# Graph layer: edge messages summed into node windows, with normalised updates

A Trainium2 kernel in raw Bass, and a series of changes to it. Each change is traced through the code, then its result is given.

The kernel first builds the DRAM tables `p_table` and `q_table` from node rows, and takes statistics over all edges in a first pass. The main path then walks 196 groups of 512 edges, four groups to a pass, with slot `j` of the buffers `w3q` and `hm` given to group `j` of a pass; the last group has two tiles instead of four. SP loads edge features into `xs` and `q_table` windows into `w3q`, and Pool gathers `p_table` rows into `ring`. PE forms the edge products in PSUM, DVE adds the gathered rows, ACT applies the ReLU, and PE's `window_sum` is added by DVE into `agg` and `gram`. Hand-placed semaphores such as `q_in`, `pre_summed`, `pre_added` and `win_summed` order all of it.

## The inputs

The reference program's inputs, by name, type and shape:

~~~text
x: float32 [6250, 96]
src: int32 [100000]
dst: int32 [100000]
edge_attr_4: float32 [100000, 4]
L0_gnn_W_node: float32 [96, 96]
L0_gnn_b_node: float32 [96]
L0_gnn_g_node: float32 [96]
L0_gnn_beta_node: float32 [96]
L0_gnn_W_edge: float32 [4, 96]
L0_gnn_b_edge: float32 [96]
L0_gnn_g_edge: float32 [96]
L0_gnn_beta_edge: float32 [96]
L0_gnn_W_msg: float32 [288, 96]
L0_gnn_b_msg: float32 [96]
L0_gnn_g_msg: float32 [96]
L0_gnn_beta_msg: float32 [96]
~~~

## The kernel

This version passes the check below. Parts that the changes do not touch are left out, as marked.

~~~python
import concourse.bass as bass
from concourse import mybir
from contextlib import ExitStack
N, E, C, EF = 6250, 100000, 96, 4
P = 128
TILE = P
TPG = 4
GROUP = TPG * TILE
NG = -(-E // GROUP)
NTILES = NG * TPG
LAST_EDGES = E - (NG - 1) * GROUP
LAST_TILES = -(-LAST_EDGES // TILE)
LAST_ROWS = LAST_EDGES - (LAST_TILES - 1) * TILE
EP = NG * GROUP
WIN = 96
NB = -(-(N + WIN) // P)
NP = NB * P
NQ = -(-NB // 4)
EPS = 1e-5
STACK = (("hi", "hi"), ("hi", "mid"), ("hi", "lo"), ("mid", "hi"), ("mid", "mid"), ("lo", "hi"))
EROWS = EF + 1
KROWS = len(STACK) * EROWS
TWIN = 30
REL_T, REL_G = KROWS, KROWS + 3
KX = KROWS + 6
ROWS, ROW_F = EP // 1024, 1024
ROW_LAST = E - (ROWS - 1) * ROW_F
SPLIT_F = EROWS * EP // P
BODY = 4
LOOPS = NG // BODY
RAW = 12
RING = 60
AHEAD = 3
IDX_W = NTILES
LN_CHUNK = 10
RAW_CHUNK = 2
NODE_CHUNK = -(-N // LOOPS)
GEN_WINS = -(-N // WIN)
M1 = C + 1
RAMP_AT = P
WN_AT = RAMP_AT + WIN
BM_AT = WN_AT + 4 * C
VEC_AT = BM_AT + C
HOT_AT = VEC_AT + 7
PACKED = HOT_AT + TWIN + WIN
P1_LOOPS = NG // 8
P1_TAIL = NG % 8 // 2
Q_LOOPS = 3
RAW_LOOPS = 3
P1_PEELED = Q_LOOPS + RAW_LOOPS
MLP_CHUNK = N // (P1_LOOPS + 1)
HW = WIN + C + 1
W_GATHER, W_SCALES, W_DIAG = (8, 4), 9, 2
def graph_layer(nc, x_rows, x_nodes, x_t, src_cols, dst_cols, dst_rows, row_bases, tile_bases, edge_rows, packed, w_edge,
                out_t):
    fp32, bf16, i32 = mybir.dt.float32, mybir.dt.bfloat16, mybir.dt.int32
    ALU, ACT, AX = mybir.AluOpType, mybir.ActivationFunctionType, mybir.AxisListType.X
    p_table = nc.dram_tensor("p_table", (NP, C), fp32, kind="Internal").ap()
    q_table = nc.dram_tensor("q_table", (NP, C), fp32, kind="Internal").ap()
    x_stack = nc.dram_tensor("x_stack", (KX, EP), bf16, kind="Internal").ap()
    with ExitStack() as ctx:
        def sb(name, shape, dt=fp32):
            return ctx.enter_context(nc.sbuf_tensor(name, shape, dt))
        def sem(name):
            return ctx.enter_context(nc.semaphore(name))
# ... lines 66 to 117 left out
        pa = ctx.enter_context(nc.psum_tensor("pa", [P, 2, 512], fp32))
        pb = ctx.enter_context(nc.psum_tensor("pb", [P, 2, 512], fp32))
        pc = ctx.enter_context(nc.psum_tensor("pc", [P, 2, 512], fp32))
        pd = ctx.enter_context(nc.psum_tensor("pd", [P, 2, 512], fp32))
        B_NODE, G_NODE, BT_NODE, G_EDGE, BT_EDGE, G_MSG, BT_MSG = range(7)
# ... lines 123 to 145 left out
        q_kept = sem("q_kept")
        q_stored = sem("q_stored")
        node_made = sem("node_made")
        node_relu = sem("node_relu")
        node_stat = sem("node_stat")
        split_step = sem("split_step")
        raw_done = [sem(f"raw_done{k}") for k in range(RAW // RAW_CHUNK)]
        agg_zeroed = sem("agg_zeroed")
        stack_stored = sem("stack_stored")
        we_ready = sem("we_ready")
        we_placed = sem("we_placed")
        bad_ready = sem("bad_ready")
        bad_counted = sem("bad_counted")
        flag_ready = sem("flag_ready")
        res_in = sem("res_in")
        sqrt_asked = sem("sqrt_asked")
        sqrt_done = sem("sqrt_done")
        shift_ready = sem("shift_ready")
        shift_made = sem("shift_made")
        p1_x = [sem(f"p1_x{k}") for k in range(4)]
        p1_lin = sem("p1_lin")
        p1_relu = sem("p1_relu")
        p1_stat = sem("p1_stat")
        main_ready = sem("main_ready")
        gather_done = [sem(f"gather_done{k}") for k in range(4)]
        gathered = sem("gathered")
        x_main = [sem(f"x_main{k}") for k in range(2)]
        q_in = [sem(f"q_in{k}") for k in range(4)]
        edge_lin = sem("edge_lin")
        edge_relu = sem("edge_relu")
        hot_lin = sem("hot_lin")
        hot_built = sem("hot_built")
        pre_summed = sem("pre_summed")
        pre_added = sem("pre_added")
        msg_relu = sem("msg_relu")
        win_summed = sem("win_summed")
        win_added = sem("win_added")
        gram_added = sem("gram_added")
        node_added = sem("node_added")
        gen_turn = sem("gen_turn")
        gen_x = sem("gen_x")
        gen_rows = sem("gen_rows")
        gen_claimed = sem("gen_claimed")
        gen_lin = sem("gen_lin")
        gen_relu = sem("gen_relu")
        gen_sum = sem("gen_sum")
        gen_dst = sem("gen_dst")
        gen_pre = sem("gen_pre")
        gen_msg = sem("gen_msg")
        gen_gram = sem("gen_gram")
        gen_hot = sem("gen_hot")
        gen_win = sem("gen_win")
        gen_step = sem("gen_step")
        messages_done = sem("messages_done")
        fold_ready = sem("fold_ready")
        fold_turned = sem("fold_turned")
# ... lines 202 to 205 left out
        N_LN = NB // LN_CHUNK
        N_RAW = RAW // RAW_CHUNK
        N_RAW_EARLY = N_RAW - Q_LOOPS
        def at(i, j):
            return i + j // BODY, j % BODY
        def num(i, j):
            return i * BODY + j
        def exists(i, j):
            return not isinstance(i, int) or 0 <= num(i, j) < NG
        def wait(eng, s, value):
            if not isinstance(value, int) or value > 0:
                eng.wait_ge(s, value)
        def tiles(i, j):
            return LAST_TILES if isinstance(i, int) and num(i, j) == NG - 1 else TPG
        def passes(eng, body):
            body(0)
            with eng.Fori(1, LOOPS - 1) as i:
                body(i)
            body(LOOPS - 1)
        assert MLP_CHUNK * (P1_LOOPS + 1) == N and NQ <= 4 * Q_LOOPS + 1
        assert RAW == 4 * RAW_LOOPS and N_RAW == N_RAW_EARLY + Q_LOOPS
        def p1_passes(eng, body, tail):
            for i in range(P1_PEELED):
                body(i)
            with eng.Fori(P1_PEELED, P1_LOOPS) as i:
                body(i)
            tail(P1_LOOPS)
        def p1_quads(i, k):
            if not isinstance(i, int) or i >= Q_LOOPS:
                return []
            u = 4 * i + k
            return [q for q in (u, u + 1) if q < NQ and (q == u or u == 4 * Q_LOOPS - 1)]
        def p1_raw_turn(i, k):
            return [NQ + 4 * (i - Q_LOOPS) + k] if isinstance(i, int) and Q_LOOPS <= i < P1_PEELED else []
        def p1_raw_table(i, k):
            return [q for t in p1_raw_turn(i, k) for q in (t - 1, t) if q >= NQ and (q < t or t == NQ + RAW - 1)]
        def p1_raw_ln(i):
            return [N_LN + N_RAW_EARLY + i] if isinstance(i, int) and i < Q_LOOPS else []
        def node_cols(i):
            return min(NODE_CHUNK, N - i * NODE_CHUNK) if isinstance(i, int) else NODE_CHUNK
        def quad(q):
            return min(4, NB - 4 * q) if q < NQ else TPG
        def rows_of(q):
            return zn[:, 4 * q:4 * q + quad(q), :] if q < NQ else raw[:, (q - NQ) * TPG:(q - NQ + 1) * TPG, :]
        def h_of(q):
            return h_t[:, 512 * q:512 * q + 128 * quad(q)] if q < NQ else hot_n[:, q % 2, :]
        def turned(q):
            return pb[0:C, q % 2, 0:128 * quad(q)] if q < NQ else pd[0:C, 1, :]
        def ln_blocks(c):
            if c < N_LN:
                return zn[:, c * LN_CHUNK:(c + 1) * LN_CHUNK, :], c * LN_CHUNK, LN_CHUNK
            k = (c - N_LN) * RAW_CHUNK * TPG
            return raw[:, k:k + RAW_CHUNK * TPG, :], NB + k, RAW_CHUNK * TPG
        def ln_quads(c):
            if c >= N_LN:
                return range(NQ + (c - N_LN) * RAW_CHUNK, NQ + (c - N_LN + 1) * RAW_CHUNK)
            return [q for q in range(NQ) if c * LN_CHUNK < 4 * q + quad(q) <= (c + 1) * LN_CHUNK]
        def ln_by_act(c):
            return LN_CHUNK // 2 if c < N_LN else 0
        def nodes(q):
            return min(512, N - 512 * q)
        def out_bank(q):
            return (pc, pb)[q % 4 // 2][0:C, q % 2, 0:nodes(q)]
        block = ctx.enter_context(nc.Block())
        @block.sync
        def _(sp):
            def stack_rows(k):
                rows = x_stack[k * EROWS:(k + 1) * EROWS, :].rearrange("r e -> (r e)")
                return rows.rearrange("(p f) -> p f", p=P)
            sp.dma_start(src_idx[:, 0:RAW * TPG], src_cols[:, 0:RAW * TPG]).then_inc(src_first, 16)
# ... lines 276 to 281 left out
            sp.dma_start(edge_f, edge_rows).then_inc(edge_in, 16)
            for q in range(NQ):
                sp.wait_ge(p_kept, q + 1)
                sp.dma_start(p_table[512 * q:512 * q + 128 * quad(q), :].rearrange("(b p) c -> p b c", p=P),
# ... lines 286 to 293 left out
            for k in range(6):
                sp.dma_start(x_stack[KROWS + k:KROWS + k + 1, :].rearrange("r (p f) -> p (r f)", p=ROWS),
                             rel_out[:, k, :]).then_inc(rel_stored, 16)
            def load_p1(i, units=4):
                for k in range(units):
                    u = i * 4 + k
                    wait(sp, p1_lin, u - 3)
                    sp.dma_start(xs[0:KROWS, k, :], x_stack[0:KROWS, bass.ts(u, 2 * GROUP)]).then_inc(p1_x[k], 16)
                if isinstance(i, int) and 0 < i <= Q_LOOPS:
                    for q in [q for j in range(4) for q in p1_quads(i - 1, j)]:
                        sp.wait_ge(q_kept, q + 1)
                        sp.dma_start(q_table[512 * q:512 * q + 128 * quad(q), :].rearrange("(b p) c -> p b c", p=P),
                                     rows_of(q)).then_inc(q_stored, 16)
            for i in range(P1_PEELED + 1):
                load_p1(i)
            with sp.Fori(P1_PEELED + 1, P1_LOOPS) as i:
                load_p1(i)
            load_p1(P1_LOOPS, P1_TAIL)
            sp.wait_ge(node_made, P1_LOOPS + 1)
            sp.wait_ge(zeroed, 1)
            sp.dma_start(agg[0:C, :].rearrange("c (a b) -> c a b", b=NP // 10),
                         zeros[0:C, :].unsqueeze(1).to_broadcast([C, 10, NP // 10])).then_inc(agg_zeroed, 16)
            sp.dma_start(agg[C:M1, :].rearrange("c (a b) -> c a b", b=NP // 16),
                         zeros[C:M1, 0:NP // 16].unsqueeze(1).to_broadcast([1, 16, NP // 16])).then_inc(agg_zeroed, 16)
            def load_res(i):
                wait(sp, node_added, i)
                n = node_cols(i)
                sp.dma_start(res[:, 0:n], x_t[:, bass.ds(i * NODE_CHUNK, n)]).then_inc(res_in, 16)
            sp.wait_ge(p1_lin, NG // 2)
            sp.wait_ge(q_stored, 16 * NQ)
            sp.wait_ge(rel_stored, 16 * 6)
            sp.wait_ge(main_ready, 1)
            sp.wait_ge(flag_ready, 1)
            outside = sp.value_load(flag[0:1, 0:1], min_val=0, max_val=2 * P)
            with sp.If(outside < 1):
                for g in range(NG):
                    i, j = at(0, g)
                    if g % 2 == 0:
                        wait(sp, hot_lin, g - 2)
                        sp.dma_start(xs[0:KX, j // 2, :], x_stack[:, g * GROUP:(g + 2) * GROUP]).then_inc(
                            x_main[j // 2], 16)
                        _, at_node = nc.values_load_multi_w_load_instructions(
                            bases[0:1, NG + g * TPG:NG + (g + 2) * TPG], [mybir.EngineType.SP], min_val=0,
                            max_val=N - 1,
                            skip_runtime_bounds_check_because="a node of an edge, below N by the kind of input")
                    wait(sp, pre_summed, g - 3)
                    for t in range(tiles(0, g)):
                        sp.dma_start(w3q[M1:M1 + TWIN, j, t, :],
                                     q_table[bass.ds(at_node[g % 2 * TPG + t], TWIN), :]).then_inc(q_in[j], 16)
                    if j == BODY - 1:
                        load_res(i)
            with sp.Else():
                with sp.Fori(0, NG) as g:
                    sp.wait_ge(gen_turn, g + 1)
                    sp.dma_start(xs[0:KX, 0, 0:GROUP], x_stack[:, bass.ds(g * GROUP, GROUP)]).then_inc(gen_x, 16)
                    sp.dma_start(gen_i[:, :], dst_cols[:, bass.ds(g * TPG, TPG)]).then_inc(gen_dst, 16)
                    sp.dma_start(src_idx[:, 0:TPG], src_cols[:, bass.ds(g * TPG, TPG)]).then_inc(gen_dst, 16)
                passes(sp, load_res)
            for q in range(NQ):
                sp.wait_ge(out_ready, q + 1)
                sp.dma_start(out_t[:, 512 * q:512 * q + nodes(q)], node_t[:, 512 * q:512 * q + nodes(q)]).then_inc(
                    out_stored, 16)
            sp.wait_ge(out_stored, 16 * NQ)
        @block.gpsimd
        def _(pool):
            def gather(g, table, done):
                for t in range(tiles(0, g)):
                    tile = g * TPG + t
                    row_gather(tile % (RING * TPG), table, src_idx[:, tile:tile + 1], done)
            def row_gather(tile, table, idx, done):
                nc.gpsimd.indirect_dma_start(
                    out=ring[:, tile * C:(tile + 1) * C], out_offset=None, in_=table,
                    in_offset=bass.IndirectOffsetOnAxis(ap=idx, axis=0)).then_inc(done, 16)
            pool.wait_ge(src_first, 16)
            for g in range(RAW):
                gather(g, x_rows, raw_done[g // RAW_CHUNK])
            pool.sem_inc(gathered, RAW)
            pool.wait_ge(src_in, 16)
            pool.wait_ge(p_stored, 16 * NQ)
            pool.wait_ge(flag_ready, 1)
            outside = pool.value_load(flag[0:1, 0:1], min_val=0, max_val=2 * P)
            with pool.If(outside < 1):
                for g in range(RAW, NG + AHEAD):
                    if g < NG:
                        if g == node_slot:
                            pool.wait_ge(q_stored, 16 * NQ)
                        if g == splits_slot:
                            pool.wait_ge(stack_stored, 16 * len(STACK))
                        wait(pool, pre_added, g + 1 - RING)
                        gather(g, p_table, gather_done[g % 4])
                    h = g - AHEAD
                    if h >= RAW:
                        pool.wait_ge(gather_done[h % 4], 64 * ((h - RAW) // 4) + 16 * tiles(0, h))
                        pool.sem_inc(gathered, 1)
            with pool.Else():
                pool.wait_ge(q_stored, 16 * NQ)
                pool.wait_ge(p_kept, NQ + RAW)
                with pool.Fori(0, NG) as g:
                    pool.wait_ge(gen_turn, g + 1)
                    pool.wait_ge(gen_dst, g * 32 + 32)
                    pool.sem_inc(gen_claimed, 1)
                    for t in range(TPG):
                        row_gather(t, p_table, src_idx[:, t:t + 1], gen_rows)
                        row_gather(TPG + t, q_table, gen_i[:, t:t + 1], gen_rows)
        @block.scalar
        def _(act):
# ... lines 400 to 403 left out
            act.dma_start(row_base[:, :], row_bases).then_inc(dst_in, 16)
            act.dma_start(bases[:, :], tile_bases).then_inc(dst_in, 16)
            def keep_h(q):
                act.wait_ge(z_turned, q + 1)
                nc.scalar.activation(h_of(q)[0:C, :], turned(q), ACT.Relu).then_inc(h_kept, 1)
            def keep_p(q):
                act.wait_ge(p_made, q + 1)
                nc.scalar.copy(rows_of(q).rearrange("p b c -> p (b c)"), pc[:, q % 2, 0:C * quad(q)]).then_inc(p_kept, 1)
            def split(s):
                act.wait_ge(split_step, 2 * s) if s else act.wait_ge(edge_in, 16)
                nc.scalar.copy(splits[:, s, :], edge_f).then_inc(split_step, 1)
            def keep_quads(c):
                for q in ln_quads(c):
                    keep_h(q)
                    if q > 0:
                        keep_p(q - 1)
                if q == NQ - 1:
                    keep_p(q)
            def ln_root(c):
                _, b0, n = ln_blocks(c)
                act.wait_ge(ln_var, c + 1)
                nc.scalar.sqrt(ln_w[:, 3, b0:b0 + n], ln_w[:, 2, b0:b0 + n]).then_inc(ln_sqrt, 1)
# ... lines 426 to 447 left out
            for k, (_, part) in enumerate(STACK):
                act.dma_start(we_stack[k * EROWS:(k + 1) * EROWS, 0:M1],
                              we_split[:, ("hi", "mid", "lo").index(part), :]).then_inc(we_placed, 16)
            act.wait_ge(p_stored, 16 * NQ)
            act.wait_ge(split_step, 5)
            def p1_unit(i, k):
                u = i * 4 + k
                act.wait_ge(p1_lin, u + 1)
                wait(act, p1_stat, u - 1)
                nc.scalar.activation(r_sb[0:C, k % 2, :], (pa, pb)[k % 2][0:C, :, :].rearrange("c a b -> c (a b)"),
                                     ACT.Relu).then_inc(p1_relu, 1)
# ... lines 459 to 469 left out
            def p1_body(i, units=4):
                for k in range(units):
                    p1_unit(i, k)
                act.wait_ge(node_made, i + 1)
                nc.scalar.activation(node_t[:, bass.ds(i * MLP_CHUNK, MLP_CHUNK)], pd[0:C, 0, 0:MLP_CHUNK], ACT.Relu,
                                     bias=vec[:, B_NODE:B_NODE + 1]).then_inc(node_relu, 1)
            p1_passes(act, p1_body, lambda i: p1_body(i, P1_TAIL))
            act.wait_ge(sqrt_asked, 1)
            nc.scalar.sqrt(sc[:, 4:6], sc[:, 2:4]).then_inc(sqrt_done, 1)
            act.wait_ge(flag_ready, 1)
            outside = act.value_load(flag[0:1, 0:1], min_val=0, max_val=2 * P)
            act.wait_ge(main_ready, 1)
            with act.If(outside < 1):
                def keep_edges(i, j):
                    i, j = at(i, j)
                    if not exists(i, j):
                        return
                    g, n = num(i, j), tiles(i, j) * TILE
                    act.wait_ge(edge_lin, g + 1)
                    wait(act, pre_summed, g - 1)
                    nc.scalar.activation(r_sb[:, j % 2, 0:n], pa[:, j % 2, 0:n], ACT.Relu).then_inc(edge_relu, 1)
                def keep_messages(i, j):
                    i, j = at(i, j)
                    if not exists(i, j):
                        return
                    g, n = num(i, j), tiles(i, j)
                    wait(act, win_summed, g - 3)
                    act.wait_ge(pre_added, g + 1)
                    nc.scalar.activation(hm[:, j, 0:n, WIN:WIN + C],
                                         pc[:, j % 2, 0:n * C].rearrange("p (t c) -> p t c", c=C),
                                         ACT.Relu).then_inc(msg_relu, 1)
                keep_edges(0, 0)
                keep_edges(0, 1)
                keep_messages(0, 0)
                def fast(i):
                    for j in range(BODY):
                        keep_edges(i, j + 2)
                        keep_messages(i, j + 1)
                passes(act, fast)
            with act.Else():
                with act.Fori(0, NG) as g:
                    act.wait_ge(gen_lin, g + 1)
                    nc.scalar.activation(r_sb[0:M1, 0, 0:GROUP], pa[0:M1, 0, :], ACT.Relu).then_inc(gen_relu, 1)
                    act.wait_ge(gen_pre, g + 1)
                    nc.scalar.activation(hm[:, 0, :, WIN:WIN + C],
                                         pc[:, 0, 0:TPG * C].rearrange("p (t c) -> p t c", c=C),
                                         ACT.Relu).then_inc(gen_msg, 1)
            act.wait_ge(sqrt_asked, 2)
            nc.scalar.sqrt(sc[:, 12:13], sc[:, 11:12]).then_inc(sqrt_done, 1)
        @block.tensor
        def _(pe):
            pe.wait_ge(consts_in, 16)
            def turn(q):
                chunk = max(c for c in range(N_LN + N_RAW) if q in ln_quads(c))
                pe.wait_ge(z_ready, chunk + 1)
                if ln_by_act(chunk):
                    pe.wait_ge(z_by_act, chunk + 1)
                wait(pe, h_kept, q - 1 if q < NQ else q)
                for b in range(quad(q)):
                    last = nc.tensor.transpose(turned(q)[:, 128 * b:128 * b + 128], rows_of(q)[:, b, :], ident[:, :])
                last.then_inc(z_turned, 1)
            def table(q, w, made):
                for b in range(quad(q)):
                    last = nc.tensor.matmul(pc[:, q % 2, C * b:C * b + C], h_of(q)[:, 128 * b:128 * b + 128], w[:, :],
                                            start=True, stop=True)
                last.then_inc(made, 1)
            turn(0)
            pe.wait_ge(h_zeroed, 16)
            for q in range(NQ):
                if q + 1 < NQ:
                    turn(q + 1)
                pe.wait_ge(h_kept, q + 1)
                wait(pe, p_kept, q - 1)
                table(q, w1, p_made)
                if q == NQ - 1:
                    pe.wait_ge(bad_ready, 1)
                    nc.tensor.matmul(pd[0:1, 0, 0:4], ones[:, :], bad[:, 4:8], start=True,
                                     stop=True).then_inc(bad_counted, 1)
            pe.wait_ge(p_kept, NQ)
            pe.wait_ge(we_placed, 16 * len(STACK))
            def p1_unit(i, k):
                u = i * 4 + k
                pe.wait_ge(p1_x[k], i * 16 + 16)
                wait(pe, p1_relu, u - 1)
                for half in range(2):
                    last = nc.tensor.matmul((pa, pb)[k % 2][0:M1, half, :], we_stack[:, 0:M1],
                                            xs[:, k, half * GROUP:(half + 1) * GROUP], start=True, stop=True)
                last.then_inc(p1_lin, 1)
                for q in p1_raw_turn(i, k):
                    turn(q)
                for q in p1_raw_table(i, k):
                    pe.wait_ge(h_kept, q + 1)
                    pe.wait_ge(p_kept, q - 1)
                    pe.wait_ge(q_kept, NQ)
                    table(q, w1, p_made)
                for q in p1_quads(i, k):
                    wait(pe, q_kept, q - 1)
                    table(q, w2, q_made)
            def p1_body(i, units=4):
                for k in range(units):
                    p1_unit(i, k)
                wait(pe, node_relu, i)
                nc.tensor.matmul(pd[0:C, 0, 0:MLP_CHUNK], wn, h_t[:, bass.ds(i * MLP_CHUNK, MLP_CHUNK)],
                                 start=True, stop=True).then_inc(node_made, 1)
            p1_passes(pe, p1_body, lambda i: p1_body(i, P1_TAIL))
            pe.wait_ge(shift_ready, 1)
            nc.tensor.matmul(pd[0:M1, 0, 0:C], t_col[:, :], w3[:, :], start=True, stop=True).then_inc(shift_made, 1)
            def keep_clock(n):
                for _ in range(n):
                    nc.tensor.matmul(pa[:, 1, :], ident_b[:, :], xs[:, 1, 0:GROUP], start=True, stop=True)
            pe.wait_ge(flag_ready, 1)
            outside = pe.value_load(flag[0:1, 0:1], min_val=0, max_val=2 * P)
            pe.wait_ge(main_ready, 1)
            with pe.If(outside < 1):
                def edges(i, j):
                    i, j = at(i, j)
                    if not exists(i, j):
                        return
                    g, n = num(i, j), tiles(i, j)
                    if j % 2 == 0:
                        pe.wait_ge(x_main[j // 2], i * 16 + 16)
                    wait(pe, edge_relu, g - 1)
                    nc.tensor.matmul(pa[:, j % 2, 0:n * TILE], we_stack[:, :],
                                     xs[:, j // 2, j % 2 * GROUP:j % 2 * GROUP + n * TILE],
                                     start=True, stop=True).then_inc(edge_lin, 1)
                    wait(pe, hot_built, g - 1)
                    for t in range(n):
                        at_edge = j % 2 * GROUP + t * TILE
                        last = nc.tensor.matmul(pb[:, j % 2, t * WIN:(t + 1) * WIN],
                                                xs[:, j // 2, at_edge:at_edge + TILE], hot_coef[:, :],
                                                start=True, stop=True)
                    last.then_inc(hot_lin, 1)
                def products(i, j):
                    i, j = at(i, j)
                    if not exists(i, j):
                        return
                    g, n = num(i, j), tiles(i, j)
                    pe.wait_ge(edge_relu, g + 1)
                    pe.wait_ge(q_in[j], i * (16 * TPG) + 16 * n)
                    wait(pe, msg_relu, g - 1)
                    for t in range(n):
                        last = nc.tensor.matmul(pc[:, j % 2, t * C:(t + 1) * C], r_sb[:, j % 2, t * TILE:(t + 1) * TILE],
                                                w3q[:, j, t, :], start=True, stop=True)
                    last.then_inc(pre_summed, 1)
                def window_sum(i, j):
                    g, n = num(i, j), tiles(i, j)
                    pe.wait_ge(msg_relu, g + 1)
                    wait(pe, win_added, g - 1)
                    pe.wait_ge(hot_built, g + 1)
                    for t in range(n):
                        last = nc.tensor.matmul(pd[0:M1, j % 2, 0:HW], hm[:, j, t, WIN:HW], hm[:, j, t, :],
                                                start=(t == 0), stop=(t == n - 1))
                    last.then_inc(win_summed, 1)
                edges(0, 0)
                edges(0, 1)
                products(0, 0)
                def fast(i):
                    for j in range(BODY):
                        edges(i, j + 2)
                        products(i, j + 1)
                        if isinstance(i, int) and num(i, j) >= NG - 2:
                            keep_clock(W_GATHER[num(i, j) - (NG - 2)])
                        window_sum(i, j)
                passes(pe, fast)
            with pe.Else():
                with pe.Fori(0, NG) as g:
                    pe.wait_ge(gen_turn, g + 1)
                    pe.wait_ge(gen_x, g * 16 + 16)
                    nc.tensor.matmul(pa[0:M1, 0, :], we_stack[:, 0:M1], xs[:, 0, 0:GROUP],
                                     start=True, stop=True).then_inc(gen_lin, 1)
                    pe.wait_ge(gen_relu, g + 1)
                    for t in range(TPG):
                        last = nc.tensor.matmul(pc[:, 0, t * C:(t + 1) * C], r_sb[0:M1, 0, t * TILE:(t + 1) * TILE],
                                                w3q[0:M1, 0, 0, :], start=True, stop=True)
                    last.then_inc(gen_sum, 1)
                    pe.wait_ge(gen_msg, g + 1)
# ... lines 646 to 660 left out
            pe.wait_ge(messages_done, 1)
            for q in range(NQ):
                wait(pe, out_ready, q - 3)
                nc.tensor.matmul(out_bank(q), s_diag[:, :], agg[:, 512 * q:512 * q + nodes(q)],
                                 start=True, stop=True).then_inc(out_made, 1)
        @block.vector
        def _(dve):
            steps = [0]
            def link(ins):
                steps[0] += 1
                ins.then_inc(dve_step, 1)
                dve.wait_ge(dve_step, steps[0])
            V = nc.vector
# ... lines 674 to 676 left out
            V.memset(we_stack[:, :], 0.0)
            V.memset(xs[:, :, :], 0.0)
            V.memset(hot_coef[:, :], 0.0)
            V.memset(gram[:, :], 0.0)
# ... lines 681 to 699 left out
            def ln_apply(c):
                rows, b0, n = ln_blocks(c)
                cols = slice(b0, b0 + n)
                dve.wait_ge(ln_sqrt, c + 1)
                link(V.reciprocal(ln_rstd[:, cols], ln_rstd[:, cols]))
                if ln_by_act(c):
                    V.scalar_tensor_tensor(ln_shift[:, cols], ln_mean[:, cols], -1.0, ln_rstd[:, cols], ALU.mult,
                                           ALU.mult).then_inc(z_scales, 1)
                for b in range(ln_by_act(c), n):
                    last = V.tensor_scalar(rows[:, b, :], rows[:, b, :], ln_mean[:, b0 + b:b0 + b + 1],
                                           ln_rstd[:, b0 + b:b0 + b + 1], ALU.subtract, ALU.mult)
                last.then_inc(z_ready, 1)
            def take_off(s):
                dve.wait_ge(split_step, 2 * s + 1)
                V.tensor_tensor(edge_f, edge_f, splits[:, s, :], ALU.subtract).then_inc(split_step, 1)
# ... lines 715 to 758 left out
            def p1_body(i, units=4):
# ... lines 760 to 773 left out
                V.bn_stats(node_st[:, bass.ds(i, 1), :].rearrange("c a s -> c (a s)"),
                           node_t[:, bass.ds(i * MLP_CHUNK, MLP_CHUNK)]).then_inc(node_stat, 1)
            p1_passes(dve, p1_body, lambda i: p1_body(i, P1_TAIL))
            dve.wait_ge(node_stat, P1_LOOPS + 1)
            V.bn_aggr(sc[:, 6:8], node_st[:, :, :].rearrange("c q s -> c (q s)"))
            dve.wait_ge(p1_stat, NG // 2)
            link(V.bn_aggr(sc[:, 0:2], edge_st[:, :, :].rearrange("c g s -> c (g s)")))
            V.tensor_scalar(sc[:, 2:3], sc[:, 1:2], EPS, None, ALU.add)
# ... lines 782 to 796 left out
            V.memset(hm[:, :, :, HW - 1:HW], 1.0)
            dve.wait_ge(p_kept, NQ + RAW)
            dve.wait_ge(shift_made, 1)
            V.tensor_tensor(w3q[C:M1, :, :, :].rearrange("p j t c -> p (j t) c"),
# ... lines 801 to 803 left out
            def add_node(i):
                n = node_cols(i)
                part = node_t[:, bass.ds(i * NODE_CHUNK, n)]
                dve.wait_ge(res_in, i * 16 + 16)
                V.scalar_tensor_tensor(part, part, sc[:, 10:11], res[:, 0:n], ALU.mult,
                                       ALU.add).then_inc(node_added, 1)
            outside = dve.value_load(flag[0:1, 0:1], min_val=0, max_val=2 * P)
            with dve.If(outside < 1):
                def build_hot(i, j):
                    i, j = at(i, j)
                    if not exists(i, j):
                        return
                    g, n = num(i, j), tiles(i, j)
                    dve.wait_ge(hot_lin, g + 1)
                    wait(dve, win_summed, g - 3)
                    V.tensor_scalar(hm[:, j, 0:n, 0:WIN], pb[:, j % 2, 0:n * WIN].rearrange("p (t w) -> p t w", w=WIN),
                                    0.0, None, ALU.max).then_inc(hot_built, 1)
                def add_gathered(i, j):
                    i, j = at(i, j)
                    if not exists(i, j):
                        return
                    g, n = num(i, j), tiles(i, j) * C
                    dve.wait_ge(pre_summed, g + 1)
                    dve.wait_ge(gathered, g + 1)
                    V.tensor_tensor(pc[:, j % 2, 0:n], pc[:, j % 2, 0:n],
                                    ring[:, bass.ds((g % RING) * (TPG * C), n)], ALU.add).then_inc(pre_added, 1)
                def add_sums(i, j, base):
                    g, n = num(i, j), tiles(i, j)
                    dve.wait_ge(win_summed, g + 1)
                    wait(dve, gram_added, g)
                    V.tensor_tensor(gram[:, :], gram[:, :], pd[0:M1, j % 2, WIN:HW], ALU.add).then_inc(gram_added, 1)
                    wait(dve, win_added, g)
                    V.tensor_tensor(agg[:, bass.ds(base, WIN)], agg[:, bass.ds(base, WIN)], pd[0:M1, j % 2, 0:WIN],
                                    ALU.add).then_inc(win_added, 1)
                for j in range(2):
                    build_hot(0, j)
                add_gathered(0, 0)
                def fast(i):
                    for j in range(BODY):
                        base = dve.value_load(bases[0:1, bass.ds(num(i, j), 1)], min_val=0, max_val=N - 1)
                        build_hot(i, j + 2)
                        add_gathered(i, j + 1)
                        add_sums(i, j, base)
                        if j == 1:
                            add_node(i)
                passes(dve, fast)
                dve.wait_ge(gram_added, NG)
                dve.wait_ge(win_added, NG)
                dve.sem_inc(messages_done, 1)
            with dve.Else():
                dve.wait_ge(src_in, 16)
                dve.sem_inc(gen_turn, 1)
                with dve.Fori(0, NG) as g:
# ... lines 857 to 877 left out
                    V.memset(flag[0:1, 0:1], 0).then_inc(gen_turn, 1)
                dve.wait_ge(gen_turn, NG + 1)
                passes(dve, add_node)
                dve.sem_inc(messages_done, 1)
# ... lines 882 to 903 left out
def kernel(**inputs):
# ... lines 905 to 959 left out
    for name in list(arrays):
        a = arrays["in_" + name] = _np.ascontiguousarray(arrays.pop(name))
        args.append(nc.dram_tensor("in_" + name, a.shape, _mybir.dt.from_np(a.dtype), kind="ExternalInput").ap())
    args.append(nc.dram_tensor("out_t", (C, N), _mybir.dt.float32, kind="ExternalOutput").ap())
# ... lines 964 to 967 left out
~~~

## The check

Each version is built for the chip and then run in the instruction-level simulator with its race detector on. The run must end, and the outputs must be finite and agree with the reference within bounds. A version can fail by a data race (a PSUM bank conflict among them), a semaphore race, a deadlock, NaN or inf, wrong values, a read of memory that it has not written, or a refusal by the build. The simulator fills memory that was never written with NaN and refuses most reads of bytes that still belong to an earlier tile.

## Change 1, to the kernel above

~~~diff
--- before.py
+++ after.py
@@ -337,7 +337,7 @@
                             max_val=N - 1,
                             skip_runtime_bounds_check_because="a node of an edge, below N by the kind of input")
                     wait(sp, pre_summed, g - 3)
-                    for t in range(tiles(0, g)):
+                    for t in range(2):
                         sp.dma_start(w3q[M1:M1 + TWIN, j, t, :],
                                      q_table[bass.ds(at_node[g % 2 * TPG + t], TWIN), :]).then_inc(q_in[j], 16)
                     if j == BODY - 1:
@@ -498,6 +498,21 @@
                     nc.scalar.activation(hm[:, j, 0:n, WIN:WIN + C],
                                          pc[:, j % 2, 0:n * C].rearrange("p (t c) -> p t c", c=C),
                                          ACT.Relu).then_inc(msg_relu, 1)
+                def load_q(i, j):
+                    i, j = at(i, j)
+                    if not exists(i, j):
+                        return
+                    g = num(i, j)
+                    wait(act, pre_summed, g - 3)
+                    _, at_node = nc.values_load_multi_w_load_instructions(
+                        bases[0:1, bass.ds(g * TPG + NG + 2, 2)], [mybir.EngineType.Activation], min_val=0, max_val=N - 1,
+                        skip_runtime_bounds_check_because="a node of an edge, below N by the kind of input")
+                    for t in range(2, tiles(i, j)):
+                        act.dma_start(w3q[M1:M1 + TWIN, j, t, :],
+                                      q_table[bass.ds(at_node[t - 2], TWIN), :]).then_inc(q_in[j], 16)
+                act.wait_ge(q_stored, 16 * NQ)
+                for g in range(BODY):
+                    load_q(0, g)
                 keep_edges(0, 0)
                 keep_edges(0, 1)
                 keep_messages(0, 0)
@@ -505,6 +520,7 @@
                     for j in range(BODY):
                         keep_edges(i, j + 2)
                         keep_messages(i, j + 1)
+                        load_q(i, j + BODY)
                 passes(act, fast)
             with act.Else():
                 with act.Fori(0, NG) as g:
~~~

The second half of each group's `q_table` window loads moves from the SP queue to a new ACT function `load_q`, which increments the same `q_in[j]`. Two things are to be checked: whether ACT's waits in `load_q` on `pre_summed` can always be met, and whether the `q_in[j]` value that `products` awaits implies that every `w3q` tile the group reads has landed.

In step `j` of pass `i`, `load_q(i, j + BODY)` awaits `pre_summed` at 4i + j + 1. ACT comes to it after `keep_messages(i, j + 1)`, which awaited `pre_added` at 4i + j + 2. `add_gathered` raises that only once `pre_summed` is 4i + j + 2. The count is already there, and the four early calls have `g - 3` of zero or less. The first place holds.

Group 195 is `(48, 3)`. SP issues two loads for it. ACT issues its loads in the last trip of the `Fori`, where `i` is a register, so `tiles(i, j)` returns 4 and two more loads go out. `q_in[3]` thus climbs from 48 * 64 = 3072 to 3136.

`products` for this group is built with integer 48, so `n` is 2 and the wait is 3072 + 32 = 3104. Any two of the four loads meet it, and nothing orders SP's against ACT's. ACT's unread tiles 2 and 3 can open the wait while tiles 0 and 1 still hold group 191's rows.

Verdict: it fails with a semaphore race.

Result: the version failed with a semaphore race.

~~~text
SemaphoreRace: PE (I-8859) waits for semaphore $169 q_in3 >= 3104, which can be met by SP (I-4352) (incremented it to 3088), SP (I-4357) (incremented it to 3104) and also by Activation (I-7988) (incremented it to 3120), Activation (I-7993) (incremented it to 3136): on hardware the wait may pass after either.
~~~

## Change 2, to the kernel above

~~~diff
--- before.py
+++ after.py
@@ -171,6 +171,7 @@
         gathered = sem("gathered")
         x_main = [sem(f"x_main{k}") for k in range(2)]
         q_in = [sem(f"q_in{k}") for k in range(4)]
+        q_by_act = [sem(f"q_by_act{k}") for k in range(4)]
         edge_lin = sem("edge_lin")
         edge_relu = sem("edge_relu")
         hot_lin = sem("hot_lin")
@@ -337,7 +338,7 @@
                             max_val=N - 1,
                             skip_runtime_bounds_check_because="a node of an edge, below N by the kind of input")
                     wait(sp, pre_summed, g - 3)
-                    for t in range(tiles(0, g)):
+                    for t in range(2):
                         sp.dma_start(w3q[M1:M1 + TWIN, j, t, :],
                                      q_table[bass.ds(at_node[g % 2 * TPG + t], TWIN), :]).then_inc(q_in[j], 16)
                     if j == BODY - 1:
@@ -498,6 +499,21 @@
                     nc.scalar.activation(hm[:, j, 0:n, WIN:WIN + C],
                                          pc[:, j % 2, 0:n * C].rearrange("p (t c) -> p t c", c=C),
                                          ACT.Relu).then_inc(msg_relu, 1)
+                def load_q(i, j):
+                    i, j = at(i, j)
+                    if not exists(i, j):
+                        return
+                    g = num(i, j)
+                    wait(act, pre_summed, g - 3)
+                    _, at_node = nc.values_load_multi_w_load_instructions(
+                        bases[0:1, bass.ds(g * TPG + NG + 2, 2)], [mybir.EngineType.Activation], min_val=0, max_val=N - 1,
+                        skip_runtime_bounds_check_because="a node of an edge, below N by the kind of input")
+                    for t in range(2, TPG):
+                        act.dma_start(w3q[M1:M1 + TWIN, j, t, :],
+                                      q_table[bass.ds(at_node[t - 2], TWIN), :]).then_inc(q_by_act[j], 16)
+                act.wait_ge(q_stored, 16 * NQ)
+                for g in range(BODY):
+                    load_q(0, g)
                 keep_edges(0, 0)
                 keep_edges(0, 1)
                 keep_messages(0, 0)
@@ -505,6 +521,7 @@
                     for j in range(BODY):
                         keep_edges(i, j + 2)
                         keep_messages(i, j + 1)
+                        load_q(i, j + BODY)
                 passes(act, fast)
             with act.Else():
                 with act.Fori(0, NG) as g:
@@ -605,7 +622,8 @@
                         return
                     g, n = num(i, j), tiles(i, j)
                     pe.wait_ge(edge_relu, g + 1)
-                    pe.wait_ge(q_in[j], i * (16 * TPG) + 16 * n)
+                    pe.wait_ge(q_in[j], i * 32 + 32)
+                    pe.wait_ge(q_by_act[j], i * 32 + 32)
                     wait(pe, msg_relu, g - 1)
                     for t in range(n):
                         last = nc.tensor.matmul(pc[:, j % 2, t * C:(t + 1) * C], r_sb[:, j % 2, t * TILE:(t + 1) * TILE],
~~~

Tiles 2 and 3 of each group's `q_table` windows are now loaded by ACT in `load_q`, counted on new semaphores `q_by_act`, while SP loads tiles 0 and 1. Two things are to be checked: whether `q_in[j]` and `q_by_act[j]` each rise by 32 for every group `products` handles, and whether `load_q` overwrites a `w3q` slot only after `products` has read it.

SP's `for t in range(2)` issues two loads of 16 for each of the 196 groups, so `q_in[j]` gains 32 per pass. On ACT the four early calls cover groups 0 to 3. Step `j` of pass `i` covers group 4(i + 1) + j, so passes 0 to 47 cover groups 4 to 195, and in pass 48 `exists` is false. `range(2, TPG)` is two loads every time, group 195 included. Both counts are 32(i + 1) after a slot's pass `i`, exactly `i * 32 + 32`, and 1568 at the end.

Slot `j` of group `g` last held group `g - 4`. `wait(act, pre_summed, g - 3)` needs groups 0 to `g - 4` summed, and the increment rides on a group's last matmul. The Trainium skill's TensorE page says matmuls complete in program order, so every read of the slot is over. ACT reaches this wait after `keep_messages` of group 4i + j + 1, which already implied a higher `pre_summed`, so no circle forms.

Verdict: it passes the check.

Result: the version passed the check.

## Change 3, to the kernel above

~~~diff
--- before.py
+++ after.py
@@ -326,22 +326,21 @@
             sp.wait_ge(flag_ready, 1)
             outside = sp.value_load(flag[0:1, 0:1], min_val=0, max_val=2 * P)
             with sp.If(outside < 1):
-                for g in range(NG):
-                    i, j = at(0, g)
-                    if g % 2 == 0:
-                        wait(sp, hot_lin, g - 2)
-                        sp.dma_start(xs[0:KX, j // 2, :], x_stack[:, g * GROUP:(g + 2) * GROUP]).then_inc(
-                            x_main[j // 2], 16)
+                def fast(i):
+                    for j in range(BODY):
+                        g = num(i, j)
+                        if j % 2 == 0:
+                            wait(sp, hot_lin, g - 2)
+                            sp.dma_start(xs[0:KX, j // 2, :], x_stack[:, bass.ds(g * GROUP, 2 * GROUP)]).then_inc(
+                                x_main[j // 2], 16)
+                        wait(sp, pre_summed, g - 3)
                         _, at_node = nc.values_load_multi_w_load_instructions(
-                            bases[0:1, NG + g * TPG:NG + (g + 2) * TPG], [mybir.EngineType.SP], min_val=0,
-                            max_val=N - 1,
-                            skip_runtime_bounds_check_because="a node of an edge, below N by the kind of input")
-                    wait(sp, pre_summed, g - 3)
-                    for t in range(tiles(0, g)):
-                        sp.dma_start(w3q[M1:M1 + TWIN, j, t, :],
-                                     q_table[bass.ds(at_node[g % 2 * TPG + t], TWIN), :]).then_inc(q_in[j], 16)
-                    if j == BODY - 1:
-                        load_res(i)
+                            bases[0:1, bass.ds(g * TPG + NG, TPG)], [mybir.EngineType.SP], min_val=0, max_val=N - 1)
+                        for t in range(tiles(i, j)):
+                            sp.dma_start(w3q[M1:M1 + TWIN, j, t, :], q_table[bass.ds(at_node[t], TWIN), :]).then_inc(
+                                q_in[j], 16)
+                    load_res(i)
+                passes(sp, fast)
             with sp.Else():
                 with sp.Fori(0, NG) as g:
                     sp.wait_ge(gen_turn, g + 1)
~~~

SP's unrolled group loop becomes a `fast` body run through `passes`, with `at_node` loaded per group and without the argument `skip_runtime_bounds_check_because`. Two things are to be checked: whether the bounds-checked `at_node` loads are accepted by the build and the run inside the loop, and whether the DMAs issued per group match the counts awaited on `x_main`, `q_in` and `res_in`.

DVE's `fast` already reads `bases` through `dve.value_load(bases[0:1, bass.ds(num(i, j), 1)], min_val=0, max_val=N - 1)`, without a skip argument and inside a `Fori` built by `passes`. SP's new read keeps the unrolled read's function and takes its columns and bounds in that way, with four columns. Its last column index is 196 + 195 * 4 + 3 = 979, the same end as the unrolled read. The text given for skipping the check states that these entries are below `N`, so a check against 0 and `N - 1` has nothing to reject.

Each pass issues one 16-count DMA per `xs` slot, so `x_main` reaches `i * 16 + 16`. `q_in[j]` gains 64 per pass. Pass 48 is built with an integer, so group 195 gets two tiles and `q_in[3]` ends at 48 * 64 + 32, the awaited value. `load_res(i)` adds 16 to `res_in` per pass, with 128 columns and then 106.

The guards remain: `hot_lin` at `g - 2` covers both groups that last read the `xs` slot, and `pre_summed` at `g - 3` covers group `g - 4` in `w3q`.

Verdict: it passes the check.

Result: the version passed the check.

## Change 4, on top of change 2

~~~diff
--- before.py
+++ after.py
@@ -508,9 +508,9 @@
                     _, at_node = nc.values_load_multi_w_load_instructions(
                         bases[0:1, bass.ds(g * TPG + NG + 2, 2)], [mybir.EngineType.Activation], min_val=0, max_val=N - 1,
                         skip_runtime_bounds_check_because="a node of an edge, below N by the kind of input")
-                    for t in range(2, TPG):
+                    for t in range(2, tiles(i, j)):
                         act.dma_start(w3q[M1:M1 + TWIN, j, t, :],
-                                      q_table[bass.ds(at_node[t - 2], TWIN), :]).then_inc(q_by_act[j], 16)
+                                      q_table[bass.ds(at_node[t - 2], TWIN), :]).then_inc(q_in[j], 16)
                 act.wait_ge(q_stored, 16 * NQ)
                 for g in range(BODY):
                     load_q(0, g)
~~~

ACT's loads in `load_q` now run to `tiles(i, j)` rather than `TPG` and increment `q_in[j]` in place of `q_by_act[j]`. Two things are to be checked: whether both thresholds that `products` awaits, on `q_in[j]` and `q_by_act[j]`, are reached for every group, and whether reaching `i * 32 + 32` on `q_in[j]` implies that SP's two tiles have landed.

SP adds 2 * 16 to `q_in[j]` for each group, and `load_q` now adds another 2 * 16 to the same semaphore, so a group brings 64 while `products` awaits only `i * 32 + 32`. That threshold is reached. `q_by_act[j]` no longer has any instruction that adds to it, so the wait for 32 on it would hold PE for ever, already in group 0. It stands one line below the `q_in[j]` wait, which PE meets first.

For group 0 that first wait is 32 on `q_in[0]`. SP issues tiles 0 and 1, and ACT issues tiles 2 and 3. Both engines have passed their waits on `q_stored`, `main_ready` and `flag_ready` by then, and `g - 3` is negative, so no wait orders one stream against the other. The Trainium skill's DMA page says transfers from different issuing engines interleave on the same 16 DMA engines, and that an intermediate value of a shared count does not tell which bytes have landed.

The count 32 can be ACT's two loads, SP's two, or parts of all four. Passing it does not imply that tiles 0 and 1 are in `w3q`.

Verdict: it fails with a semaphore race.

Result: the version failed with a semaphore race.

~~~text
SemaphoreRace: PE (I-8600) waits for semaphore $166 q_in0 >= 32, which can be met by Activation (I-7697) (incremented it to 16), Activation (I-7702) (incremented it to 32) and also by SP (I-273) (incremented it to 48), SP (I-278) (incremented it to 64): on hardware the wait may pass after either.
~~~
